# A change to a kernel

A Trainium2 kernel in Tile for eight cores. Each change is traced through the code before it is run; then its result is given, and at the end why.

## The inputs

From the reference program:

~~~python
kernel_name = 'mk_conv_seq_d1_conv_nchw512_be1c3b'
_drawn_inputs = setup_float32
def setup_float32(seed: int = 0):
    np.random.seed(seed)
    _w = jnp.asarray
    def _rec_inputs():
        import jax
        import jax.numpy as jnp
        _gk = jax.random.key(0)
        x = 7.22e-05 + 1 * jax.random.normal(jax.random.fold_in(_gk, 1), (16, 512, 32, 32), jnp.float32)
        return x
    x = _rec_inputs()
    def _L0_conv_setup():
        import jax, jax.numpy as jnp
        import numpy as np
        EPS_W = 0.0001
        EPS_PIX = 1e-08
        B_CONTRIB = 0.3
        def normalize_weight(w, eps=EPS_W):
            O = w.shape[0]
            fan_in = w.size // O
            wf = w.reshape(O, fan_in)
            n = jnp.linalg.norm(wf, axis=1, keepdims=True)
            alpha = np.float32(np.sqrt(1.0 / fan_in, dtype=np.float32))
            return (wf / (eps + alpha * n)).reshape(w.shape)
        def pixnorm(x, eps=EPS_PIX):
            return x / jnp.sqrt(jnp.mean(x * x, axis=-1, keepdims=True) + eps)
        key = jax.random.key(0)
        k1, k2, k3 = jax.random.split(key, 3)
        B, C, H, W = (16, 512, 32, 32)
        x = jax.random.normal(k1, (B, C, H, W), dtype=jnp.float32)
        w_proj = jax.random.normal(k2, (3 * C, C, 1, 1), dtype=jnp.float32)
        w_out = jax.random.normal(k3, (C, C, 1, 1), dtype=jnp.float32)
        return {'x': x, 'w_proj': w_proj, 'w_out': w_out}
    _L0_conv_all = _L0_conv_setup()
    _L0_conv_in = {k: v for k, v in _L0_conv_all.items() if k in ('w_proj', 'w_out', )}
    del _L0_conv_all
    return {
        "x": x,
        "L0_conv_w_proj": _L0_conv_in["w_proj"],
        "L0_conv_w_out": _L0_conv_in["w_out"],
    }
def setup_float32(seed=0):
    import zlib
    import numpy as np
    out = dict(_drawn_inputs(seed))
    spreads = {}
    factors = {}
    for name, (base, spread) in spreads.items():
        noise = np.random.default_rng([zlib.crc32(name.encode()), seed]).standard_normal(out[name].shape)
        drawn = base * np.exp(spread * noise) if base else spread * noise
        out[name] = jnp.asarray(drawn.astype(out[name].dtype))
    for name, factor in factors.items():
        out[name] = (out[name] * factor).astype(out[name].dtype)
    return out
def setup_inputs():
    return {k: jnp.asarray(v).astype(jnp.bfloat16) for k, v in setup_float32(0).items()}
~~~

## The kernel

This version passes the check below.

~~~python
import math
from collections import deque
from concourse import mybir, bass
from concourse.libnrt import PhysicalAddress, get_dma_mask_from_physical, logical_to_physical_core_id
from concourse.masks import make_identity
BF = mybir.dt.bfloat16
F32 = mybir.dt.float32
ACT = mybir.ActivationFunctionType
ALU = mybir.AluOpType
ET = mybir.EngineType
AX = mybir.AxisListType
NB, CT, NP, N = 2, 4, 4, 1024
EPS_W, EPS_PIX, B_C = 1e-4, 1e-8, 0.3
A_C = 1.0 - B_C
DIV = math.sqrt(A_C * A_C + B_C * B_C)
def input_shard_spec():
    return {"x": (("core_a", "core_b", "hbm"), None, None, None)}
def kernel(tc, ins, outs):
    nc = tc.nc
    x, wp, wo, out = ins["x"], ins["L0_conv_w_proj"], ins["L0_conv_w_out"], outs[0]
    PE, V, S, G = nc.tensor, nc.vector, nc.scalar, nc.gpsimd
    xv = x[:, :, :, :].rearrange("b (t p) h w -> b t p (h w)", p=128)
    ov = out[:, :, :, :].rearrange("b (t p) h w -> b t p (h w)", p=128)
    wpv = wp[:, :, :, :].rearrange("(p e t d) c u v -> t e d p (c u v)", p=NP, e=2, t=3, d=64)
    wov = wo[:, :, :, :].rearrange("(t p) c u v -> p t (c u v)", p=128)
    from contextlib import ExitStack
    with ExitStack() as es:
        pool = lambda name, bufs, **k: es.enter_context(tc.tile_pool(name=name, bufs=bufs, **k))
        cp = pool("const", 1)
        dp = pool("dram", 1, space=bass.MemoryType.DRAM)
        wk = pool("work", 2)
        qkp = pool("qk", 3)
        ppool = pool("probs", 2)
        ps_s = pool("ps_s", 3, space=bass.MemoryType.PSUM)
        ps_m = pool("ps_m", 2, space=bass.MemoryType.PSUM)
        land = [[dp.tile([7, CT, 128, 512], BF, name=f"land{b}_{h}") for h in range(2)] for b in range(NB)]
        cc = es.enter_context(tc.collective(
            replica_groups=[list(range(8))],
            shared_outs=[land[b][h][:] for b in range(NB) for h in range(2)], sems=4))
        es.enter_context(tc.manual_schedule(engines={ET.PE}))
        wq = [[cp.tile([128, 512], BF, name=f"w{t}_{p}") for p in range(NP)] for t in range(3)]
        wor = cp.tile([128, CT, 512], BF, name="wor")
        xs = [cp.tile([128, CT, N], BF, name=f"x{b}") for b in range(NB)]
        for t in range(3):
            for e in range(2):
                nc.sync.dma_start(out=wq[t][0][e * 64:e * 64 + 64, :], in_=wpv[t, e][:, 0])
        for c in range(CT):
            nc.scalar.dma_start(out=xs[0][:, c, :], in_=xv[0, c])
        for p in range(1, NP):
            for t in range(3):
                for e in range(2):
                    nc.sync.dma_start(out=wq[t][p][e * 64:e * 64 + 64, :], in_=wpv[t, e][:, p])
        nc.sync.dma_start(out=wor[:], in_=wov)
        for c in range(CT):
            nc.sync.dma_start(out=xs[1][:, c, :], in_=xv[1, c])
        ident = cp.tile([128, 128], BF, name="ident")
        make_identity(nc, ident[:])
        sel = cp.tile([128, 2], BF, name="sel")
        G.memset(sel[:], 0.0)
        G.memset(sel[0:64, 0:1], 1.0 / 64)
        G.memset(sel[64:128, 1:2], 1.0 / 64)
        epsc = cp.tile([128, 1], F32, name="epsc")
        G.memset(epsc[:], EPS_PIX)
        S.preload_act_table_set("natural_log_exp_and_others")
        wnorm = cp.tile([128, 16], F32, name="wnorm")
        wscale = cp.tile([128, 16], F32, name="wscale")
        wT = [[cp.tile([128, CT, 128], BF, name=f"wT{t}_{p}") for p in range(NP)] for t in range(3)]
        woT = [cp.tile([128, CT, 128], BF, name=f"woT{c}") for c in range(CT)]
        def w_norms(srcs, col, mul):
            n = len(srcs)
            for i, s in enumerate(srcs):
                sq = wk.tile([128, 512], BF, name="wsq")
                S.activation(sq[:], s, ACT.Square, accum_out=wnorm[:, col + i:col + i + 1])
            ws_ = wscale[:, col:col + n]
            S.activation(ws_, wnorm[:, col:col + n], ACT.Ln)
            S.activation(ws_, ws_, ACT.Exp, scale=0.5)
            V.tensor_scalar(ws_, ws_, EPS_W * math.sqrt(512.0), 1.0 / mul, op0=ALU.add, op1=ALU.mult)
            V.reciprocal(ws_, ws_)
        def w_transpose(src, col, dst):
            ws = wk.tile([128, 512], BF, name="ws")
            V.tensor_scalar(ws[:], src, wscale[:, col:col + 1], None, op0=ALU.mult)
            pt = ps_m.tile([128, 512], BF, name="pt", tag="mm")
            for c in range(CT):
                PE.transpose(pt[:, c * 128:c * 128 + 128], ws[:, c * 128:c * 128 + 128], ident[:])
            V.tensor_copy(dst[:].rearrange("p a b -> p (a b)"), pt[:])
        qk = {}
        vx = {}
        def proj_half(b, p, t, h):
            def go():
                if h == 0:
                    raw = wk.tile([128, N], BF, name=f"raw{t}")
                    sq = wk.tile([128, N], BF, name=f"sq{t}")
                    nrm = qkp.tile([128, N], BF, name=f"qk{t}")
                    qk[b, p, t] = (raw, sq, nrm)
                raw, sq, nrm = qk[b, p, t]
                pm = ps_m.tile([128, 512], F32, name="pm", tag="mm")
                for c in range(CT):
                    PE.matmul(pm[:], wT[t][p][:, c, :], xs[b][:, c, h * 512:h * 512 + 512],
                              start=c == 0, stop=c == CT - 1)
                sl = slice(h * 512, h * 512 + 512)
                V.tensor_copy(raw[:, sl], pm[:])
                G.tensor_tensor(sq[:, sl], raw[:, sl], raw[:, sl], op=ALU.mult)
            return go
        norms = {}
        def norm_sums(b, p):
            def go():
                pm = ps_m.tile([128, 2, 8, 2], F32, name="pss", tag="mm")
                for t in range(2):
                    sq = qk[b, p, t][1]
                    for i in range(8):
                        PE.matmul(pm[:, t, i, :], sq[:, i * 128:i * 128 + 128], sel[:], start=True, stop=True)
                ms, r = vx[b, p][2], vx[b, p][3]
                V.tensor_copy(ms[:, 0:2], pm[:])
                rl = wk.tile([128, 3, 8, 2], F32, name="lnms")
                S.activation(rl[:], ms[:], ACT.Ln, bias=epsc[:, 0:1])
                S.activation(r[:], rl[:], ACT.Exp, scale=-0.5)
                vr, ve = vx[b, p][:2]
                G.tensor_tensor(ve[:, :, :, 0:64], vr[:].rearrange("p a (e d) -> p a e d", e=2),
                                r[:, 2].unsqueeze(3).to_broadcast([128, 8, 2, 64]), op=ALU.mult)
            return go
        def norm_half(b, p, t, h):
            def go():
                raw, sq, nrm = qk[b, p, t]
                r = vx[b, p][3]
                sl = slice(h * 512, h * 512 + 512)
                pm = ps_m.tile([128, 512], F32, name="pm", tag="mm")
                for i in range(4):
                    for e in range(2):
                        PE.matmul(pm[e * 64:e * 64 + 64, i * 128:i * 128 + 128],
                                  r[:, t, h * 4 + i, e:e + 1].to_broadcast([128, 64]), ident[:],
                                  start=True, stop=True)
                V.tensor_tensor(nrm[:, sl], raw[:, sl], pm[:], op=ALU.mult)
            return go
        def proj_v(b, p, h):
            def go():
                if h == 0:
                    vr = wk.tile([128, 8, 128], BF, name="vr")
                    ve = qkp.tile([128, 8, 2, 65], BF, name="ve")
                    ms = wk.tile([128, 3, 8, 2], F32, name="ms")
                    r = wk.tile([128, 3, 8, 2], BF, name="r")
                    vx[b, p] = (vr, ve, ms, r)
                    G.memset(ve[:, :, :, 64:65], 1.0)
                vr, ve, ms, r = vx[b, p]
                pm = ps_m.tile([128, 512], F32, name="pm", tag="mm")
                for j in range(4):
                    for c in range(CT):
                        tok = (h * 4 + j) * 128
                        PE.matmul(pm[:, j * 128:j * 128 + 128], xs[b][:, c, tok:tok + 128], wT[2][p][:, c, :],
                                  start=c == 0, stop=c == CT - 1)
                vh = vr[:, h * 4:h * 4 + 4, :].rearrange("p a b -> p (a b)")
                V.tensor_copy(vh, pm[:])
                vs = wk.tile([128, 512], BF, name="vs")
                G.tensor_tensor(vs[:], vh, vh, op=ALU.mult)
                V.tensor_reduce(ms[:, 2, h * 4:h * 4 + 4, :], vs[:].rearrange("p (a e d) -> p a e d", d=64, e=2),
                                axis=AX.X, op=ALU.add)
                if h:
                    V.tensor_scalar(ms[:, 2], ms[:, 2], 1.0 / 64, None, op0=ALU.mult)
            return go
        probs = {}
        def window(b, p, j):
            if j == 0:
                probs[b, p] = ppool.tile([128, 8, 2, N], BF, name="P")
            P = probs[b, p]
            q, k = qk[b, p, 0][2], qk[b, p, 1][2]
            tiles = []
            for h in range(2):
                st = ps_s.tile([128, 2, 512], F32, name="st")
                for e in range(2):
                    sl = slice(e * 64, e * 64 + 64)
                    PE.matmul(st[:, e, :], k[sl, j * 128:j * 128 + 128], q[sl, h * 512:h * 512 + 512],
                              start=True, stop=True)
                tiles.append(st)
            for h in range(2):
                S.activation(P[:, j, :, h * 512:h * 512 + 512], tiles[h][:], ACT.Exp, scale=0.125)
        oall = {}
        def av(b, p, e, h):
            def go():
                if (b, p) not in oall:
                    oall[b, p] = wk.tile([128, 8, 128], BF, name="oall")
                P, ve = probs[b, p], vx[b, p][1]
                po = ps_m.tile([128, 4, 65], F32, name="po", tag="mm")
                for i in range(4):
                    for j in range(8):
                        it = (h * 4 + i) * 128
                        PE.matmul(po[:, i, :], P[:, j, e, it:it + 128], ve[:, j, e, :], start=j == 0, stop=j == 7)
                rl = wk.tile([128, 4], F32, name="rl")
                V.reciprocal(rl[:], po[:, :, 64])
                c0 = e * 64
                V.tensor_tensor(oall[b, p][:, h * 4:h * 4 + 4, c0:c0 + 64], po[:, :, 0:64],
                                rl[:].unsqueeze(2).to_broadcast([128, 4, 64]), op=ALU.mult)
            return go
        oT = {}
        def o_transpose(b, p):
            def go():
                oT[b, p] = cp.tile([128, N], BF, name=f"oT{b}_{p}")
                pt = ps_m.tile([128, N], BF, name="pt", tag="mm")
                for i in range(8):
                    PE.transpose(pt[:, i * 128:i * 128 + 128], oall[b, p][:, i, :], ident[:])
                V.tensor_copy(oT[b, p][:], pt[:])
            return go
        ys = {}
        def out_proj(b, h, co):
            def go():
                if co == 0:
                    ys[b, h] = cp.tile([128, CT, 512], BF, name=f"y{b}_{h}")
                pm = ps_m.tile([128, 512], F32, name="pm", tag="mm")
                sl = slice(h * 512, h * 512 + 512)
                for p in range(NP):
                    PE.matmul(pm[:], woT[co][:, p, :], oT[b, p][:, sl], start=p == 0, stop=p == NP - 1)
                V.scalar_tensor_tensor(out=ys[b, h][:, co, :], in0=xs[b][:, co, sl], scalar=A_C / DIV, in1=pm[:],
                                       op0=ALU.mult, op1=ALU.add)
                if co == CT - 1:
                    send(b, h)
            return go
        first = [True]
        def send(b, h):
            y, ld, sem = ys[b, h], land[b][h], cc.sems[b * 2 + h]
            for arm in tc.SwitchCoreId([ET.Pool, ET.SP], n=128):
                r = arm.logical % 8
                if r == 0:
                    if first[0]:
                        cc.wait_entry_barrier(synchronizes=[ld[:]])
                    tot = 0
                    for rr in range(1, 8):
                        ph = logical_to_physical_core_id(arm.logical + rr, 0)
                        tot += get_dma_mask_from_physical(ph, arm.pa.phys).bit_count()
                    cc.wait_inc(sem, tot, acquire=[ld[:]])
                    nc.sync.dma_start(out=ov[b].rearrange("t p f -> p t f")[:, :, h * 512:h * 512 + 512], in_=y[:])
                    for rr in range(1, 8):
                        nc.sync.dma_start(out=ov[2 * rr + b, :, :, h * 512:h * 512 + 512], in_=ld[rr - 1])
                else:
                    pa = PhysicalAddress.from_phys(logical_to_physical_core_id(arm.logical - r, 0))
                    mask = get_dma_mask_from_physical(arm.pa.phys, pa.phys)
                    cc.remote_dma(ld[r - 1].rearrange("t p f -> p t f"), y[:], remote_sem=sem,
                                  pid=pa.pnc, routing_id=pa.rid, dma_engine_mask=mask)
            first[0] = False
        w_norms([wq[t][0][:] for t in range(3)], 0, 1.0)
        for t in range(3):
            w_transpose(wq[t][0][:], t, wT[t][0])
        def qkv(b, p):
            return [proj_half(b, p, 0, 0), proj_half(b, p, 0, 1), proj_half(b, p, 1, 0), proj_half(b, p, 1, 1),
                    proj_v(b, p, 0), proj_v(b, p, 1),
                    norm_sums(b, p), norm_half(b, p, 0, 0), norm_half(b, p, 0, 1), norm_half(b, p, 1, 0), norm_half(b, p, 1, 1)]
        for f in qkv(0, 0):
            f()
        for p in range(1, NP):
            w_norms([wq[t][p][:] for t in range(3)], 3 * p, 1.0)
        w_norms([wor[:, c, :] for c in range(CT)], 12, B_C / DIV)
        pairs = [(b, p) for b in range(NB) for p in range(NP)]
        for n, (b, p) in enumerate(pairs):
            fill = []
            if n + 1 < len(pairs):
                nb_, np_ = pairs[n + 1]
                if nb_ == 0:
                    fill += [lambda t=t: w_transpose(wq[t][np_][:], 3 * np_ + t, wT[t][np_]) for t in range(3)]
                q_ = qkv(nb_, np_)
            else:
                q_ = []
            if n:
                pb, pp = pairs[n - 1]
                a_ = [av(pb, pp, e, h) for e in range(2) for h in range(2)] + [o_transpose(pb, pp)]
            else:
                a_ = []
            while q_ or a_:
                if q_:
                    fill.append(q_.pop(0))
                if a_:
                    fill.append(a_.pop(0))
            if n == 3:
                fill += [lambda c=c: w_transpose(wor[:, c, :], 12 + c, woT[c]) for c in range(CT)]
            if n in (5, 6):
                fill += [out_proj(0, n - 5, co) for co in range(CT)]
            per = len(fill) / 8.0
            done = 0
            for j in range(8):
                window(b, p, j)
                while done < min(len(fill), round(per * (j + 1))):
                    fill[done]()
                    done += 1
        b, p = pairs[-1]
        for e in range(2):
            for h in range(2):
                av(b, p, e, h)()
        o_transpose(b, p)()
        for h in range(2):
            for co in range(CT):
                out_proj(b, h, co)()
~~~

## The check

Each version is built for the chip and then run in the instruction-level simulator with its race detector on. The run must end, and the outputs must be finite and agree with the reference within bounds. A version can fail by a data race, a semaphore race, a deadlock, NaN or inf, wrong values, a read of memory that it has not written, or a refusal by the build. The simulator fills memory that was never written with NaN and refuses most reads of bytes that still belong to an earlier tile. Tile gives a tile its slot at its first write; tiles of one tag take their slots in the order in which the code first writes them, while other ready work may be reordered; a deadlock over slots is found when the kernel is built.

## Change 1, to the kernel above

~~~diff
--- before.py
+++ after.py
@@ -10,6 +10,7 @@
 ET = mybir.EngineType
 AX = mybir.AxisListType
 NB, CT, NP, N = 2, 4, 4, 1024
+WIN = 2
 EPS_W, EPS_PIX, B_C = 1e-4, 1e-8, 0.3
 A_C = 1.0 - B_C
 DIV = math.sqrt(A_C * A_C + B_C * B_C)
@@ -21,7 +22,7 @@
     PE, V, S, G = nc.tensor, nc.vector, nc.scalar, nc.gpsimd
     xv = x[:, :, :, :].rearrange("b (t p) h w -> b t p (h w)", p=128)
     ov = out[:, :, :, :].rearrange("b (t p) h w -> b t p (h w)", p=128)
-    wpv = wp[:, :, :, :].rearrange("(p e t d) c u v -> t e d p (c u v)", p=NP, e=2, t=3, d=64)
+    wpv = wp[:, :, :, :].rearrange("(p e t d) c u v -> e d p t (c u v)", p=NP, e=2, t=3, d=64)
     wov = wo[:, :, :, :].rearrange("(t p) c u v -> p t (c u v)", p=128)
     from contextlib import ExitStack
     with ExitStack() as es:
@@ -29,8 +30,8 @@
         cp = pool("const", 1)
         dp = pool("dram", 1, space=bass.MemoryType.DRAM)
         wk = pool("work", 2)
-        qkp = pool("qk", 3)
-        ppool = pool("probs", 2)
+        qkp = pool("qk", 4)
+        ppool = pool("probs", 3)
         ps_s = pool("ps_s", 3, space=bass.MemoryType.PSUM)
         ps_m = pool("ps_m", 2, space=bass.MemoryType.PSUM)
         land = [[dp.tile([7, CT, 128, 512], BF, name=f"land{b}_{h}") for h in range(2)] for b in range(NB)]
@@ -38,33 +39,26 @@
             replica_groups=[list(range(8))],
             shared_outs=[land[b][h][:] for b in range(NB) for h in range(2)], sems=4))
         es.enter_context(tc.manual_schedule(engines={ET.PE}))
-        wq = [[cp.tile([128, 512], BF, name=f"w{t}_{p}") for p in range(NP)] for t in range(3)]
+        wr = cp.tile([128, NP, 3, 512], BF, name="wr")
         wor = cp.tile([128, CT, 512], BF, name="wor")
         xs = [cp.tile([128, CT, N], BF, name=f"x{b}") for b in range(NB)]
-        for t in range(3):
+        for e, q in ((0, nc.sync), (1, nc.scalar)):
+            q.dma_start(out=wr[e * 64:e * 64 + 64, 0], in_=wpv[e][:, 0])
+        for c in range(0, CT, 2):
+            nc.sync.dma_start(out=xs[0][:, c:c + 2, :], in_=xv[0].rearrange("t p f -> p t f")[:, c:c + 2])
+        for p in range(1, NP):
             for e in range(2):
-                nc.sync.dma_start(out=wq[t][0][e * 64:e * 64 + 64, :], in_=wpv[t, e][:, 0])
-        for c in range(CT):
-            nc.scalar.dma_start(out=xs[0][:, c, :], in_=xv[0, c])
-        for p in range(1, NP):
-            for t in range(3):
-                for e in range(2):
-                    nc.sync.dma_start(out=wq[t][p][e * 64:e * 64 + 64, :], in_=wpv[t, e][:, p])
+                nc.sync.dma_start(out=wr[e * 64:e * 64 + 64, p], in_=wpv[e][:, p])
         nc.sync.dma_start(out=wor[:], in_=wov)
-        for c in range(CT):
-            nc.sync.dma_start(out=xs[1][:, c, :], in_=xv[1, c])
+        nc.sync.dma_start(out=xs[1][:], in_=xv[1].rearrange("t p f -> p t f"))
         ident = cp.tile([128, 128], BF, name="ident")
         make_identity(nc, ident[:])
-        sel = cp.tile([128, 2], BF, name="sel")
-        G.memset(sel[:], 0.0)
-        G.memset(sel[0:64, 0:1], 1.0 / 64)
-        G.memset(sel[64:128, 1:2], 1.0 / 64)
         epsc = cp.tile([128, 1], F32, name="epsc")
         G.memset(epsc[:], EPS_PIX)
         S.preload_act_table_set("natural_log_exp_and_others")
         wnorm = cp.tile([128, 16], F32, name="wnorm")
         wscale = cp.tile([128, 16], F32, name="wscale")
-        wT = [[cp.tile([128, CT, 128], BF, name=f"wT{t}_{p}") for p in range(NP)] for t in range(3)]
+        wT = [cp.tile([128, CT, 384], BF, name=f"wT{p}") for p in range(NP)]
         woT = [cp.tile([128, CT, 128], BF, name=f"woT{c}") for c in range(CT)]
         def w_norms(srcs, col, mul):
             n = len(srcs)
@@ -79,139 +73,95 @@
         def w_transpose(src, col, dst):
             ws = wk.tile([128, 512], BF, name="ws")
             V.tensor_scalar(ws[:], src, wscale[:, col:col + 1], None, op0=ALU.mult)
+            pt = ps_m.tile([128, CT, 128], BF, name="pt", tag="mm")
+            for c in range(CT):
+                PE.transpose(pt[:, c, :], ws[:, c * 128:c * 128 + 128], ident[:])
+            V.tensor_copy(dst, pt[:])
+        qkv = {}
+        def qkv_proj(b, p, g):
+            if g == 0:
+                raw = wk.tile([128, 8, 384], BF, name="raw")
+                ve = qkp.tile([128, 8, 2, 65], BF, name="ve")
+                qkT = qkp.tile([128, 2, N], BF, name="qkT")
+                ms = wk.tile([128, 8, 6], F32, name="ms")
+                r = wk.tile([128, 8, 6], BF, name="r")
+                qkn = wk.tile([128, 8, 256], BF, name="qkn")
+                qkv[b, p] = dict(raw=raw, ve=ve, qkT=qkT, ms=ms, r=r, qkn=qkn)
+                G.memset(ve[:, :, :, 64:65], 1.0)
+            d = qkv[b, p]
+            raw, ms, r = d["raw"], d["ms"], d["r"]
+            for t in (2 * g, 2 * g + 1):
+                pm = ps_m.tile([128, 384], F32, name="pm", tag="mm")
+                for c in range(CT):
+                    PE.matmul(pm[:], xs[b][:, c, t * 128:t * 128 + 128], wT[p][:, c, :], start=c == 0, stop=c == CT - 1)
+                V.tensor_copy(raw[:, t, :], pm[:])
+            two = raw[:, 2 * g:2 * g + 2, :]
+            sq = wk.tile([128, 2, 384], BF, name="sq")
+            G.tensor_tensor(sq[:], two, two, op=ALU.mult)
+            V.tensor_reduce(ms[:, 2 * g:2 * g + 2, :], sq[:].rearrange("p t (s d) -> p t s d", d=64), axis=AX.X, op=ALU.add)
+            if g % 2:
+                hs = slice(2 * g - 2, 2 * g + 2)
+                ln = wk.tile([128, 4, 6], F32, name="ln")
+                S.activation(ln[:], ms[:, hs, :], ACT.Ln, bias=epsc[:, 0:1], scale=1.0 / 64)
+                S.activation(r[:, hs, :], ln[:], ACT.Exp, scale=-0.5)
+                rw = raw[:, hs, :].rearrange("p t (s d) -> p t s d", d=64)
+                G.tensor_tensor(d["qkn"][:, hs, :].rearrange("p t (s d) -> p t s d", d=64), rw[:, :, 0:4, :],
+                                r[:, hs, 0:4].unsqueeze(3).to_broadcast([128, 4, 4, 64]), op=ALU.mult)
+                G.tensor_tensor(d["ve"][:, hs, :, 0:64], rw[:, :, 4:6, :],
+                                r[:, hs, 4:6].unsqueeze(3).to_broadcast([128, 4, 2, 64]), op=ALU.mult)
+        def qkv_transpose(b, p, h):
+            d = qkv[b, p]
+            pt = ps_m.tile([128, 2, 512], BF, name="pt", tag="mm")
+            for s_ in range(2):
+                for i in range(4):
+                    PE.transpose(pt[:, s_, i * 128:i * 128 + 128], d["qkn"][:, h * 4 + i, s_ * 128:s_ * 128 + 128], ident[:])
+            V.tensor_copy(d["qkT"][:, :, h * 512:h * 512 + 512], pt[:])
+        probs = {}
+        def scores(u, j):
+            b, p, h = u
+            if j == 0:
+                probs[u] = ppool.tile([128, 8, 2, 512], BF, name="P")
+            qkT = qkv[b, p]["qkT"]
+            st = ps_s.tile([128, 2, 512], F32, name="st")
+            for e in range(2):
+                sl = slice(e * 64, e * 64 + 64)
+                PE.matmul(st[:, e, :], qkT[sl, 1, j * 128:j * 128 + 128], qkT[sl, 0, h * 512:h * 512 + 512],
+                          start=True, stop=True)
+            return st
+        def exps(u, j, st):
+            S.activation(probs[u][:, j], st[:], ACT.Exp, scale=0.125)
+        oall, oT, ys = {}, {}, {}
+        def av(u, e):
+            b, p, h = u
+            if e == 0:
+                oall[u] = wk.tile([128, 4, 128], BF, name="oall")
+            P, ve = probs[u], qkv[b, p]["ve"]
+            po = ps_m.tile([128, 4, 65], F32, name="po", tag="mm")
+            for i in range(4):
+                for j in range(8):
+                    PE.matmul(po[:, i, :], P[:, j, e, i * 128:i * 128 + 128], ve[:, j, e, :], start=j == 0, stop=j == 7)
+            rl = wk.tile([128, 4], F32, name="rl")
+            V.reciprocal(rl[:], po[:, :, 64])
+            V.tensor_tensor(oall[u][:, :, e * 64:e * 64 + 64], po[:, :, 0:64],
+                            rl[:].unsqueeze(2).to_broadcast([128, 4, 64]), op=ALU.mult)
+        def o_transpose(u):
+            b, p, h = u
+            oT[u] = cp.tile([128, 512], BF, name=f"oT{b}_{p}_{h}")
             pt = ps_m.tile([128, 512], BF, name="pt", tag="mm")
-            for c in range(CT):
-                PE.transpose(pt[:, c * 128:c * 128 + 128], ws[:, c * 128:c * 128 + 128], ident[:])
-            V.tensor_copy(dst[:].rearrange("p a b -> p (a b)"), pt[:])
-        qk = {}
-        vx = {}
-        def proj_half(b, p, t, h):
-            def go():
-                if h == 0:
-                    raw = wk.tile([128, N], BF, name=f"raw{t}")
-                    sq = wk.tile([128, N], BF, name=f"sq{t}")
-                    nrm = qkp.tile([128, N], BF, name=f"qk{t}")
-                    qk[b, p, t] = (raw, sq, nrm)
-                raw, sq, nrm = qk[b, p, t]
-                pm = ps_m.tile([128, 512], F32, name="pm", tag="mm")
-                for c in range(CT):
-                    PE.matmul(pm[:], wT[t][p][:, c, :], xs[b][:, c, h * 512:h * 512 + 512],
-                              start=c == 0, stop=c == CT - 1)
-                sl = slice(h * 512, h * 512 + 512)
-                V.tensor_copy(raw[:, sl], pm[:])
-                G.tensor_tensor(sq[:, sl], raw[:, sl], raw[:, sl], op=ALU.mult)
-            return go
-        norms = {}
-        def norm_sums(b, p):
-            def go():
-                pm = ps_m.tile([128, 2, 8, 2], F32, name="pss", tag="mm")
-                for t in range(2):
-                    sq = qk[b, p, t][1]
-                    for i in range(8):
-                        PE.matmul(pm[:, t, i, :], sq[:, i * 128:i * 128 + 128], sel[:], start=True, stop=True)
-                ms, r = vx[b, p][2], vx[b, p][3]
-                V.tensor_copy(ms[:, 0:2], pm[:])
-                rl = wk.tile([128, 3, 8, 2], F32, name="lnms")
-                S.activation(rl[:], ms[:], ACT.Ln, bias=epsc[:, 0:1])
-                S.activation(r[:], rl[:], ACT.Exp, scale=-0.5)
-                vr, ve = vx[b, p][:2]
-                G.tensor_tensor(ve[:, :, :, 0:64], vr[:].rearrange("p a (e d) -> p a e d", e=2),
-                                r[:, 2].unsqueeze(3).to_broadcast([128, 8, 2, 64]), op=ALU.mult)
-            return go
-        def norm_half(b, p, t, h):
-            def go():
-                raw, sq, nrm = qk[b, p, t]
-                r = vx[b, p][3]
-                sl = slice(h * 512, h * 512 + 512)
-                pm = ps_m.tile([128, 512], F32, name="pm", tag="mm")
-                for i in range(4):
-                    for e in range(2):
-                        PE.matmul(pm[e * 64:e * 64 + 64, i * 128:i * 128 + 128],
-                                  r[:, t, h * 4 + i, e:e + 1].to_broadcast([128, 64]), ident[:],
-                                  start=True, stop=True)
-                V.tensor_tensor(nrm[:, sl], raw[:, sl], pm[:], op=ALU.mult)
-            return go
-        def proj_v(b, p, h):
-            def go():
-                if h == 0:
-                    vr = wk.tile([128, 8, 128], BF, name="vr")
-                    ve = qkp.tile([128, 8, 2, 65], BF, name="ve")
-                    ms = wk.tile([128, 3, 8, 2], F32, name="ms")
-                    r = wk.tile([128, 3, 8, 2], BF, name="r")
-                    vx[b, p] = (vr, ve, ms, r)
-                    G.memset(ve[:, :, :, 64:65], 1.0)
-                vr, ve, ms, r = vx[b, p]
-                pm = ps_m.tile([128, 512], F32, name="pm", tag="mm")
-                for j in range(4):
-                    for c in range(CT):
-                        tok = (h * 4 + j) * 128
-                        PE.matmul(pm[:, j * 128:j * 128 + 128], xs[b][:, c, tok:tok + 128], wT[2][p][:, c, :],
-                                  start=c == 0, stop=c == CT - 1)
-                vh = vr[:, h * 4:h * 4 + 4, :].rearrange("p a b -> p (a b)")
-                V.tensor_copy(vh, pm[:])
-                vs = wk.tile([128, 512], BF, name="vs")
-                G.tensor_tensor(vs[:], vh, vh, op=ALU.mult)
-                V.tensor_reduce(ms[:, 2, h * 4:h * 4 + 4, :], vs[:].rearrange("p (a e d) -> p a e d", d=64, e=2),
-                                axis=AX.X, op=ALU.add)
-                if h:
-                    V.tensor_scalar(ms[:, 2], ms[:, 2], 1.0 / 64, None, op0=ALU.mult)
-            return go
-        probs = {}
-        def window(b, p, j):
-            if j == 0:
-                probs[b, p] = ppool.tile([128, 8, 2, N], BF, name="P")
-            P = probs[b, p]
-            q, k = qk[b, p, 0][2], qk[b, p, 1][2]
-            tiles = []
-            for h in range(2):
-                st = ps_s.tile([128, 2, 512], F32, name="st")
-                for e in range(2):
-                    sl = slice(e * 64, e * 64 + 64)
-                    PE.matmul(st[:, e, :], k[sl, j * 128:j * 128 + 128], q[sl, h * 512:h * 512 + 512],
-                              start=True, stop=True)
-                tiles.append(st)
-            for h in range(2):
-                S.activation(P[:, j, :, h * 512:h * 512 + 512], tiles[h][:], ACT.Exp, scale=0.125)
-        oall = {}
-        def av(b, p, e, h):
-            def go():
-                if (b, p) not in oall:
-                    oall[b, p] = wk.tile([128, 8, 128], BF, name="oall")
-                P, ve = probs[b, p], vx[b, p][1]
-                po = ps_m.tile([128, 4, 65], F32, name="po", tag="mm")
-                for i in range(4):
-                    for j in range(8):
-                        it = (h * 4 + i) * 128
-                        PE.matmul(po[:, i, :], P[:, j, e, it:it + 128], ve[:, j, e, :], start=j == 0, stop=j == 7)
-                rl = wk.tile([128, 4], F32, name="rl")
-                V.reciprocal(rl[:], po[:, :, 64])
-                c0 = e * 64
-                V.tensor_tensor(oall[b, p][:, h * 4:h * 4 + 4, c0:c0 + 64], po[:, :, 0:64],
-                                rl[:].unsqueeze(2).to_broadcast([128, 4, 64]), op=ALU.mult)
-            return go
-        oT = {}
-        def o_transpose(b, p):
-            def go():
-                oT[b, p] = cp.tile([128, N], BF, name=f"oT{b}_{p}")
-                pt = ps_m.tile([128, N], BF, name="pt", tag="mm")
-                for i in range(8):
-                    PE.transpose(pt[:, i * 128:i * 128 + 128], oall[b, p][:, i, :], ident[:])
-                V.tensor_copy(oT[b, p][:], pt[:])
-            return go
-        ys = {}
+            for i in range(4):
+                PE.transpose(pt[:, i * 128:i * 128 + 128], oall[u][:, i, :], ident[:])
+            V.tensor_copy(oT[u][:], pt[:])
         def out_proj(b, h, co):
-            def go():
-                if co == 0:
-                    ys[b, h] = cp.tile([128, CT, 512], BF, name=f"y{b}_{h}")
-                pm = ps_m.tile([128, 512], F32, name="pm", tag="mm")
-                sl = slice(h * 512, h * 512 + 512)
-                for p in range(NP):
-                    PE.matmul(pm[:], woT[co][:, p, :], oT[b, p][:, sl], start=p == 0, stop=p == NP - 1)
-                V.scalar_tensor_tensor(out=ys[b, h][:, co, :], in0=xs[b][:, co, sl], scalar=A_C / DIV, in1=pm[:],
-                                       op0=ALU.mult, op1=ALU.add)
-                if co == CT - 1:
-                    send(b, h)
-            return go
+            if co == 0:
+                ys[b, h] = cp.tile([128, CT, 512], BF, name=f"y{b}_{h}")
+            pm = ps_m.tile([128, 512], F32, name="pm", tag="mm")
+            sl = slice(h * 512, h * 512 + 512)
+            for p in range(NP):
+                PE.matmul(pm[:], woT[co][:, p, :], oT[b, p, h][:], start=p == 0, stop=p == NP - 1)
+            V.scalar_tensor_tensor(out=ys[b, h][:, co, :], in0=xs[b][:, co, sl], scalar=A_C / DIV, in1=pm[:],
+                                   op0=ALU.mult, op1=ALU.add)
+            if co == CT - 1:
+                send(b, h)
         first = [True]
         def send(b, h):
             y, ld, sem = ys[b, h], land[b][h], cc.sems[b * 2 + h]
@@ -234,54 +184,82 @@
                     cc.remote_dma(ld[r - 1].rearrange("t p f -> p t f"), y[:], remote_sem=sem,
                                   pid=pa.pnc, routing_id=pa.rid, dma_engine_mask=mask)
             first[0] = False
-        w_norms([wq[t][0][:] for t in range(3)], 0, 1.0)
-        for t in range(3):
-            w_transpose(wq[t][0][:], t, wT[t][0])
-        def qkv(b, p):
-            return [proj_half(b, p, 0, 0), proj_half(b, p, 0, 1), proj_half(b, p, 1, 0), proj_half(b, p, 1, 1),
-                    proj_v(b, p, 0), proj_v(b, p, 1),
-                    norm_sums(b, p), norm_half(b, p, 0, 0), norm_half(b, p, 0, 1), norm_half(b, p, 1, 0), norm_half(b, p, 1, 1)]
-        for f in qkv(0, 0):
-            f()
-        for p in range(1, NP):
-            w_norms([wq[t][p][:] for t in range(3)], 3 * p, 1.0)
-        w_norms([wor[:, c, :] for c in range(CT)], 12, B_C / DIV)
-        pairs = [(b, p) for b in range(NB) for p in range(NP)]
-        for n, (b, p) in enumerate(pairs):
-            fill = []
-            if n + 1 < len(pairs):
-                nb_, np_ = pairs[n + 1]
-                if nb_ == 0:
-                    fill += [lambda t=t: w_transpose(wq[t][np_][:], 3 * np_ + t, wT[t][np_]) for t in range(3)]
-                q_ = qkv(nb_, np_)
+        units = [(0, p, h) for p in range(NP) for h in range(2)] + [(1, p, h) for h in range(2) for p in range(NP)]
+        done = {}
+        work = []
+        def add(urg, cost, lag, needs, name, emit):
+            work.append((urg, len(work), cost, lag, needs, name, emit))
+        first_use = {}
+        for n, (b, p, h) in enumerate(units):
+            first_use.setdefault((b, p), n)
+        for (b, p), n in first_use.items():
+            if b == 0:
+                for t in range(3):
+                    add(n - 2.0, 300, 900, [], ("w", p, t),
+                        lambda p=p, t=t: w_transpose(wr[:, p, t, :], 3 * p + t, wT[p][:, :, t * 128:t * 128 + 128]))
+            for g in range(4):
+                add(n - 1.5, 1600, 7500, [("w", p, t) for t in range(3)], ("A", b, p, g),
+                    lambda b=b, p=p, g=g: qkv_proj(b, p, g))
+            for h in range(2):
+                add(n - 0.8, 530, 1200, [("A", b, p, 2 * h), ("A", b, p, 2 * h + 1)], ("T", b, p, h),
+                    lambda b=b, p=p, h=h: qkv_transpose(b, p, h))
+        for c in range(CT):
+            add(7.2, 300, 900, [], ("wo", c), lambda c=c: w_transpose(wor[:, c, :], 12 + c, woT[c][:]))
+        for n, u in enumerate(units):
+            b, p, h = u
+            for e in range(2):
+                add(n + 1, 1070, 1200, [("P", u)], ("AV", u, e), lambda u=u, e=e: av(u, e))
+            add(n + 1.3, 270, 900, [("AV", u, 0), ("AV", u, 1)], ("OT", u), lambda u=u: o_transpose(u))
+        for b in range(NB):
+            for h in range(2):
+                last = max(n for n, u in enumerate(units) if u[0] == b and u[2] == h)
+                for co in range(CT):
+                    add(last + 2.5, 1050, 900, [("OT", (b, p, h)) for p in range(NP)] + [("wo", co)], ("Y", b, h, co),
+                        lambda b=b, h=h, co=co: out_proj(b, h, co))
+        work.sort(key=lambda w: w[:2])
+        w_norms([wr[:, 0, t, :] for t in range(3)], 0, 1.0)
+        t, act, free = 0.0, 0.0, [0.0] * 3
+        tiles = deque((u, j) for u in units for j in range(8))
+        normed = 0
+        while work or tiles:
+            ready = lambda need: all(done.get(x, 1e18) <= t for x in need)
+            if tiles:
+                u, j = tiles[0]
+                b, p, h = u
+                k = units.index(u)
+                need = [("T", b, p, 0), ("T", b, p, 1)] if j == 0 else []
+                if j == 0 and k >= 3:
+                    need += [("AV", units[k - 3], e) for e in range(2)]
+                free.sort()
+                n = min(WIN, 8 - j)
+                if ready(need) and free[n - 1] <= t + 108:
+                    t += 108
+                    sts = []
+                    for i in range(n):
+                        tiles.popleft()
+                        sts.append(scores(u, j + i))
+                        t += 263
+                        act = max(act, t + 350) + 904
+                        free[i] = act + 250
+                    for i in range(n):
+                        exps(u, j + i, sts[i])
+                    t += 108
+                    if j + n == 8:
+                        done["P", u] = act + 300
+                    continue
+            for i, w in enumerate(work):
+                if ready(w[4]):
+                    break
             else:
-                q_ = []
-            if n:
-                pb, pp = pairs[n - 1]
-                a_ = [av(pb, pp, e, h) for e in range(2) for h in range(2)] + [o_transpose(pb, pp)]
-            else:
-                a_ = []
-            while q_ or a_:
-                if q_:
-                    fill.append(q_.pop(0))
-                if a_:
-                    fill.append(a_.pop(0))
-            if n == 3:
-                fill += [lambda c=c: w_transpose(wor[:, c, :], 12 + c, woT[c]) for c in range(CT)]
-            if n in (5, 6):
-                fill += [out_proj(0, n - 5, co) for co in range(CT)]
-            per = len(fill) / 8.0
-            done = 0
-            for j in range(8):
-                window(b, p, j)
-                while done < min(len(fill), round(per * (j + 1))):
-                    fill[done]()
-                    done += 1
-        b, p = pairs[-1]
-        for e in range(2):
-            for h in range(2):
-                av(b, p, e, h)()
-        o_transpose(b, p)()
-        for h in range(2):
-            for co in range(CT):
-                out_proj(b, h, co)()
+                t += 100
+                continue
+            work.pop(i)
+            w[6]()
+            t += w[2]
+            done[w[5]] = t + w[3]
+            if w[5][0] == "A" and w[5][3] == 0 and normed < 4:
+                normed += 1
+                if normed < NP:
+                    w_norms([wr[:, normed, t_, :] for t_ in range(3)], 3 * normed, 1.0)
+                else:
+                    w_norms([wor[:, c, :] for c in range(CT)], 12, B_C / DIV)
~~~

### Trace

1. Hunks in order.
 - `WIN = 2` is added.
 - `wpv` is reordered to `e d p t (c u v)`.
 - `qkp` goes from 3 to 4 buffers and `ppool` from 2 to 3.
 - The twelve `wq` tiles become one `wr` [128, 4, 3, 512]. The loads are merged and `sel` is gone.
 - `wT` becomes four tiles [128, 4, 384]. `w_transpose` takes an AP as its destination.
 - Projection becomes token-major in `qkv_proj`, and `qkv_transpose` makes `qkT`.
 - `scores`/`exps` use halves of 512 queries. `P` is [128, 8, 2, 512], and `oT` is one tile per (b, p, h).
 - The fixed fill loop becomes a work list with a simulated clock `t`, and `w_norms` calls are issued from inside that loop.

2. Loads. `wpv[e][:, p]` is [64, 3, 512], and `wr[e * 64:e * 64 + 64, p]` is [64, 3, 512]. Row e*64+d of `wr[:, p, t, :]` holds the weight row (p, e, t, d), the same content as the old `wq[t][p]`. The `xs` loads pair [128, 2, 1024] with [128, 2, 1024]. Every part of `wr` has a writer ahead of its readers in the code, so the shapes and sources agree.

3. PSUM and SBUF space. `st` is [128, 2, 512] F32, two banks, times 3 is 6 banks. Tag `mm` has 2 slots of one bank. The sum is 8 of 8. The largest `mm` tile is `pt` [128, 2, 512] BF at 2048 bytes, exactly a bank.
 SBUF per partition is about 82 KiB of constants, 30 KiB of `work`, 24 KiB of `qk` and 48 KiB of `probs`. That is about 185 KiB, against the roughly 208 KiB usable that the Trainium skill's page "SBUF — State Buffer" gives. There is room.

4. Operands. `qkv_proj` multiplies `xs` [128 channels, 128 tokens] by `wT[p][:, c, :]` [128, 384], giving 384 fp32 columns, 1536 bytes, inside one bank. The GpSimd operations read `raw`, `r` and `sq`, all in SBUF, so GpSimd has no PSUM operand. The columns of `raw` are q for e=0,1, k for e=0,1 and v for e=0,1, so slots 0:4 go to `qkn` and 4:6 to `ve`, as the code slices them. `ms` is scaled by 1/64 inside the `Ln` activation, replacing what `sel` carried. The mathematics holds.

5. New question: who writes `wscale[:, 3:4]` before `w_transpose(wr[:, 1, 0, :], 3, ...)` reads it? The reader is `V.tensor_scalar(ws[:], src, wscale[:, col:col + 1], ...)`. The writers are only `w_norms` calls: one ahead of the loop, `w_norms([wr[:, 0, t, :] ...], 0, 1.0)`, filling columns 0 to 2, and those in the loop's tail under `if w[5][0] == "A" and w[5][3] == 0 and normed < 4`. In the old code `w_norms` for p = 1..3 and for `wor` stood ahead of every fill. Now the order depends on the clock, so it has to be run.

6. Sort keys. For b = 0, `first_use` of (0, p) is n = 2p. Thus ("w",0,t) has urgency -2.0, ("A",0,0,g) -1.5, ("T",0,0,h) -0.8, ("w",1,t) 0.0 and ("A",0,1,g) 0.5. Every `AV` item is at 1 or later. The ("w", p, t) items carry `needs` `[]`, so nothing ties them to their norms.

7. Loop trips by hand.
 - t = 0: the tile at the front needs ("T",0,0,0), which is not done. The first ready item is ("w",0,0); t = 300, done at 1200.
 - t = 300: ("w",0,1); t = 600, done at 1500.
 - t = 600: ("w",0,2); t = 900, done at 1800.
 - t = 900: ("A",0,0,0) needs `done <= t` for all three; 1800 > 900, not ready. The other A items are alike. T items read 1e18. The next in order is ("w",1,0) with `needs` empty, and `ready([])` is true. It is emitted; t = 1200.
 - t = 1200: A still lacks 1500 and 1800. ("w",1,1) is emitted; t = 1500.
 - t = 1500: A lacks 1800. ("w",1,2) is emitted; t = 1800.
 - t = 1800: ("A",0,0,0) is ready and emitted. Only then does the tail make `normed` 1 and call `w_norms` with column 3.

8. Can anything reorder the norms ahead of those three readers? Tile tracks dependencies by the access history in the order of the code. At the three reads, columns 3 to 5 of `wscale` have no writer, so there is no read-after-write edge. The later `S.activation(ws_, ..., ACT.Ln)` on those columns instead has a write-after-read edge on the three readers and follows them. The reads are therefore of bytes never written on every schedule. `wscale` comes from the one-buffer `const` pool under its own name, and its first write, columns 0 to 2, has already taken its slot. Those columns hold nothing but the fill, NaN.

9. Where that goes: `ws` becomes NaN, the transposes carry it into `wT[1]`, and `qkv_proj(b, 1, g)` reads it. The loop never emits ("w",1,t) again, so both batches would be NaN in pair 1, and `out_proj` sums over all p.

10. Later norms, continuing the trips. The four A items of pair 0 run to t = 8200. Then ("A",0,1,0) is picked at 0.5, ahead of ("w",2,t) at 2.0, and brings `w_norms` for p = 2 first. For p = 2 the order comes out right; p = 3 and `wor` have the same missing edge but were not traced to a fault.

11. Other places, briefly. `WIN` = 2 uses 2 of the 3 `st` slots per trip, each `st` being read by its `exps` right after the pair of `scores`, so the ring turns over. For `P`, the `need` line asks for the `AV` items of `units[k - 3]` before the fourth allocation, matching three buffers. The two `mm` slots are each filled and drained inside one function. `send` and its semaphores are unchanged, and `y` is complete at `co == CT - 1`.

12. Weighing. The layout, space, slots and collective show no fault in these lines. The certain and earliest fault is in the emission order: three `w_transpose` calls for p = 1 read `wscale[:, 3:6]` before any instruction writes it. NaN in the outputs would be its consequence, so the forecast names the read of never-written memory, with NaN as the nearest alternative label.

Verdict before the run: it reads memory that it has not written, or goes out of bounds (chance of passing: 3 in 100).

### Result

The version read memory that it had not written, or went out of bounds.

~~~text
concourse.bass_interp.WorkerFailure: Worker process crashed during simulation: 1 (exit code 1), 2 (exit code 1), 3 (exit code 1), 4 (exit code 1), 5 (exit code 1), 6 (exit code 1), 7 (exit code 1), 8 (exit code 1)
Worker 1 raised RuntimeError: Attempt to read data for sbuf tensor wscale_148 (id: 13) accessed memory that's uninitialized
(The other workers' errors are in this exception's `raised`, and on stderr.)
~~~

## Trying a fix

Steps 5 to 8 found it: `wscale_148` is `wscale`, whose columns 3:6 the pair 1 `w_transpose` calls read before `w_norms`. Pair 3 slips too: ("w", 3, t) comes at t = 16560 with `normed` 2. All norms must precede the loop; gating would let ("A", 1, 0, g) overtake.

~~~diff
--- before.py
+++ after.py
@@ -218,8 +218,9 @@
                         lambda b=b, h=h, co=co: out_proj(b, h, co))
         work.sort(key=lambda w: w[:2])
-        w_norms([wr[:, 0, t, :] for t in range(3)], 0, 1.0)
+        for p in range(NP):
+            w_norms([wr[:, p, t_, :] for t_ in range(3)], 3 * p, 1.0)
+        w_norms([wor[:, c, :] for c in range(CT)], 12, B_C / DIV)
         t, act, free = 0.0, 0.0, [0.0] * 3
         tiles = deque((u, j) for u in units for j in range(8))
-        normed = 0
         while work or tiles:
             ready = lambda need: all(done.get(x, 1e18) <= t for x in need)
@@ -258,8 +259,2 @@
             t += w[2]
             done[w[5]] = t + w[3]
-            if w[5][0] == "A" and w[5][3] == 0 and normed < 4:
-                normed += 1
-                if normed < NP:
-                    w_norms([wr[:, normed, t_, :] for t_ in range(3)], 3 * normed, 1.0)
-                else:
-                    w_norms([wor[:, c, :] for c in range(CT)], 12, B_C / DIV)
~~~

All 16 columns of `wscale` are written in code order before any `w_transpose`, so each read gets its edge. The work list and its clock stay as they were, and no tile is added. The projections still come in the order of the pairs, so the four `qkT` slots should turn over. A slot deadlock or another fault that the first one hid remains possible, but is less likely than a pass. Chance of passing: 85 in 100.

The patched version passed the check.

The pass confirms that norms issued ahead of their readers in the code close the read. This is a cure, though not run on a chip. "All norms must precede the loop" is false: each `w_norms` need only precede its own `w_transpose` calls. The overtaking was computed by hand, not run, and for one gating. The patch gives up issuing norms between projections; no run tested the pair 3 or `wor` norms alone.

## Why change 1 failed

Tile orders a read only behind writes that precede it in the code, and a later write is placed behind the read. The message names `wscale` but no columns; columns 3:6 come from the trace. Before the change the norms of pairs 1 to 3 and of `wor` stood ahead of the fill loop, and that position protected every later transpose. A chip would give wrong values: `wT[1]` would be scaled by leftover SBUF contents (not run).

The trace in hindsight. Step 7 decided it, by running the work list's clock from 0 to 1800; step 8 showed that the missing writer cannot be scheduled ahead.

Step 10 holds where it says "The four A items of pair 0 run to t = 8200. Then ("A",0,1,0) is picked". 1800 + 4 × 1600 is indeed 8200; the other pair's A waits only on `("w", 1, t)`, done at 2100, 2400 and 2700, while `("T", 0, 0, 0)` needs A items whose lag is 7500: the second ends at 5000 and is done at 12500. So that pick is right.

Step 10 left p = 3 untraced, and the fault is there as well. The second pair's A items and `("T", 0, 0, 0)` run to 15130, and the three `("w", 2, t)` and `("T", 0, 0, 1)` to 16560. `("A", 0, 2, 0)` waits until 17460, so `("w", 3, 0)` goes first, before the norms of pair 3. The `wor` norms were not traced to a fault.

Step 2 is false in one shape: [128, 2, 1024] fits the two loads of `xs[0]` only, since `xs[1]` is loaded whole as [128, 4, 1024] on both sides; the verdict does not rest on it. Step 4 is false where it has GpSimd read `sq`: `G.tensor_tensor(sq[:], two, two, op=ALU.mult)` writes it, and `V.tensor_reduce` reads it. All of it is in SBUF, so its conclusion that GpSimd has no PSUM operand stands.

The failing result settles that the checker stops at the read itself, before NaN reaches an output. The patched version's pass bears out the conclusions of steps 3, 4 and 11 as far as the check goes: no fault in space, operands or slots lay behind the first one.

To carry over. When a fixed emission order is replaced by a list that picks whatever is ready, check that every producer of what an item reads is either emitted before the list starts or named in the item's `needs`. Where neither holds, run the clock through the idle gaps, later ones included, where items are pulled ahead.
